# A change to a kernel

A Trainium2 kernel in raw Bass. Each change is traced through the code before it is run; then its result is given, and at the end why.

## The inputs

From the reference program:

~~~python
kernel_name = 'mk_prb_d1_jaxref_r8_15db8b'
_drawn_inputs = setup_inputs
def setup_inputs(seed: int=0):
    np.random.seed(seed)
    _w = jnp.asarray
    def _L0_attn_setup():
        import jax, jax.numpy as jnp
        import numpy as np
        B, S, D, H = (4, 256, 128, 16)
        DK = D // H
        def apply_rope(x, pos, inv_freq):
            sincos = pos[:, :, None].astype(jnp.float32) * inv_freq
            sin = jnp.repeat(jnp.sin(sincos), 2, axis=-1)[:, None]
            cos = jnp.repeat(jnp.cos(sincos), 2, axis=-1)[:, None]
            x_rot = jnp.stack([-x[..., 1::2], x[..., ::2]], axis=-1).reshape(x.shape)
            return x * cos + x_rot * sin
        key = jax.random.key(seed)
        ks = jax.random.split(key, 5)
        scale = 1.0 / np.sqrt(D)
        x = jax.random.normal(ks[0], (B, S, D), dtype=jnp.float32)
        W_q = jax.random.normal(ks[1], (D, D), dtype=jnp.float32) * scale
        W_k = jax.random.normal(ks[2], (D, D), dtype=jnp.float32) * scale
        W_v = jax.random.normal(ks[3], (D, D), dtype=jnp.float32) * scale
        W_o = jax.random.normal(ks[4], (D, D), dtype=jnp.float32) * scale
        return {'x': x, 'W_q': W_q, 'W_k': W_k, 'W_v': W_v, 'W_o': W_o}
    _L0_attn_in = _L0_attn_setup()
    def _L0_ffn_setup():
        import jax, jax.numpy as jnp
        import numpy as np
        E, K, D, F = (8, 2, 128, 512)
        EPS = 1e-06
        B, S = (2, 128)
        key = jax.random.key(seed)
        ks = jax.random.split(key, 6)
        s_in = 1.0 / np.sqrt(D)
        s_mid = 1.0 / np.sqrt(F)
        return {'x': jax.random.normal(ks[0], (B, S, D), dtype=jnp.float32), 'Wg': jax.random.normal(ks[1], (D, E), dtype=jnp.float32) * s_in, 'gamma': jnp.ones((E, D), dtype=jnp.float32), 'beta': jnp.zeros((E, D), dtype=jnp.float32), 'W1': jax.random.normal(ks[2], (E, D, F), dtype=jnp.float32) * s_in, 'b1': jnp.zeros((E, F), dtype=jnp.float32), 'W2': jax.random.normal(ks[3], (E, F, D), dtype=jnp.float32) * s_mid, 'b2': jnp.zeros((E, D), dtype=jnp.float32)}
    _L0_ffn_in = _L0_ffn_setup()
    _d = {'L0_attn_x': _L0_attn_in['x'], 'L0_attn_W_q': _L0_attn_in['W_q'], 'L0_attn_W_k': _L0_attn_in['W_k'], 'L0_attn_W_v': _L0_attn_in['W_v'], 'L0_attn_W_o': _L0_attn_in['W_o'], 'L0_ffn_Wg': _L0_ffn_in['Wg'], 'L0_ffn_gamma': _L0_ffn_in['gamma'], 'L0_ffn_beta': _L0_ffn_in['beta'], 'L0_ffn_W1': _L0_ffn_in['W1'], 'L0_ffn_b1': _L0_ffn_in['b1'], 'L0_ffn_W2': _L0_ffn_in['W2'], 'L0_ffn_b2': _L0_ffn_in['b2']}
    _x0 = _d['L0_attn_x']
    _d['L0_attn_x'] = jax.random.normal(jax.random.fold_in(jax.random.key(seed), 1), (4, 1024, 128), dtype=_x0.dtype)
    del _x0
    return _d
def setup_inputs(seed=0):
    import zlib
    import numpy as np
    out = dict(_drawn_inputs(seed))
    spreads = {'L0_ffn_gamma': (1.0, 0.2),
     'L0_ffn_beta': (0.0, 0.316),
     'L0_ffn_b1': (0.0, 0.319),
     'L0_ffn_b2': (0.0, 0.1)}
    factors = {}
    for name, (base, spread) in spreads.items():
        noise = np.random.default_rng([zlib.crc32(name.encode()), seed]).standard_normal(out[name].shape)
        drawn = base * np.exp(spread * noise) if base else spread * noise
        out[name] = jnp.asarray(drawn.astype(out[name].dtype))
    for name, factor in factors.items():
        out[name] = (out[name] * factor).astype(out[name].dtype)
    return out
~~~

## The kernel

This version passes the check below. Parts that the changes do not touch are left out, as marked.

~~~python
import math
from contextlib import ExitStack
import numpy as np
import concourse.bass as bass
from concourse import mybir
F32 = mybir.dt.float32
F32R = mybir.dt.float32r
BF16 = mybir.dt.bfloat16
I32 = mybir.dt.int32
U32 = mybir.dt.uint32
ALU = mybir.AluOpType
ACT = mybir.ActivationFunctionType
AX = mybir.AxisListType
P = 128
B, S, D = 4, 1024, 128
H, DK = 16, 8
E, F = 8, 512
T = B * S // P
TB = S // P
CH = 512
KB = S // P
FC = F // P
VW = DK + 1
QUADS = H // 4 * B
PER_QUAD = 2 * KB
PER_BATCH = 4 * PER_QUAD
STEPS = B * PER_BATCH
UNITS = 4
COPIES = 4
HIGH_BITS = -4096
ROPE_ORDER = ((0, 0), (0, 1), (1, 1), (1, 0))
SLOT_TILES = 72
TILE_BUFFERS = 4
SCATTER_LAG = TILE_BUFFERS + 2
NAME_FROM = 5
FIRST_ROW = 2 * TB * NAME_FROM
GROUP = 8
GROUPS = 2 * T // GROUP
W_LEN = F + F + FC + 2 + D
W2_AT, B1_AT, GA_AT, BE_AT, B2_AT = F, 2 * F, 2 * F + FC, 2 * F + FC + 1, 2 * F + FC + 2
LATE_E = 4
SCALE = 1.0 / math.sqrt(DK)
SAFE = 60.0
SWAPPED = [i ^ 1 for i in range(32)]
WO_AT, COLUMNS_AT = 3, 5
TURN_AT = {6: (1, 0), 7: (1, 1), 9: (2, 0), 11: (2, 1), 13: (3, 0), 15: (3, 1)}
VALUES_AT = {7 + k: (1 + k // 4, k % 4) for k in range(4 * (B - 1))}
TOP_AT = {4: 0, 11: 1, 15: 2, 19: 3}
XH_AT = 18
ROUTE_AT, RANKS_AT, PLACE_AT, SLOTS_AT = 20, 21, 23, 24
MARK_AT = {27 + 2 * g: g for g in range(GROUPS)}
INVERT_AT = {30 + 2 * g: g for g in range(GROUPS)}
TOKENS_AT = 46
PLAIN_AT = {46 + 2 * r: (1, r) for r in range(4)}
PLAIN_AT.update({PER_BATCH * b + 37 + 4 * r: (b + 1, r) for b in range(1, B - 1) for r in range(4)})
SPLIT_AT = {n + 1: piece for n, piece in PLAIN_AT.items()}
SQUARE_AT = {n + 3: piece for n, piece in PLAIN_AT.items()}
PROJECT_AT = {PER_BATCH * (b + 1) + 3 + 2 * h: (b, h) for b in range(B - 1) for h in range(2)}
PROJECT_AT[STEPS - 4] = (B - 1, 0)
FFN_FROM, DENSE_TILES = 54, 0
FREE_STEPS = [n for n in range(FFN_FROM, STEPS) if n not in PLAIN_AT and n not in PROJECT_AT]
FIRST, SECOND, WEIGHTS_AT = {}, {}, {}
used = 0
for t in range(SLOT_TILES):
    FIRST[FREE_STEPS[used]] = t
    used += t < SLOT_TILES - DENSE_TILES
    SECOND[FREE_STEPS[used]] = t - 1
    WEIGHTS_AT[FREE_STEPS[used]] = t + 2
    used += 1
SECOND[FREE_STEPS[used]] = SLOT_TILES - 1
SECOND = {n: t for n, t in SECOND.items() if t >= 0}
WEIGHTS_AT = {n: t for n, t in WEIGHTS_AT.items() if t < SLOT_TILES}
LEAVES_BANK = [n for n in SECOND if n not in FIRST and n % KB]
NORM_AT = {min(n for n in LEAVES_BANK if n >= max(m for m in SQUARE_AT if SQUARE_AT[m][0] == b) + 1): b
           for b in range(1, B)}
FLAG_AT = {min(m for m in LEAVES_BANK if m >= n + 2): b for n, b in NORM_AT.items()}
BRANCH_AT = 61
LOAD_AT = max(SECOND) + 2
MERGE_AT = {LOAD_AT + 8 + 5 * b: b for b in range(B)}
def bank_uses():
    count, use = [0, 0], {}
    def take(k, *piece):
        count[k] += 1
        use[piece] = count[k]
    take(0, "turn", 0, 0)
    take(1, "turn", 0, 1)
    take(0, "norm", 0)
    take(0, "bound", 0)
    for n in range(STEPS):
        if n == WO_AT:
            take(0, "wo")
        if n == COLUMNS_AT:
            take(1, "rows")
        if n in TURN_AT:
            take(0, "turn", *TURN_AT[n])
        if n in VALUES_AT:
            take(1, "values", *VALUES_AT[n])
        if n == RANKS_AT:
            take(1, "ranks")
        if n == min(INVERT_AT):
            take(1, "tokens")
        if n in PLAIN_AT:
            take(0, "plain", *PLAIN_AT[n])
        if n in NORM_AT:
            take(0, "norm", NORM_AT[n])
        if n in FLAG_AT:
            take(0, "bound", FLAG_AT[n])
        if n in PROJECT_AT:
            take(0, "out", *PROJECT_AT[n])
        if n == FFN_FROM - 1:
            take(1, "tile", 0)
        if n in FIRST:
            if FIRST[n] + 1 < SLOT_TILES:
                take(1, "tile", FIRST[n] + 1)
            take(0, "one", FIRST[n])
        if n in SECOND:
            take(1, "two", SECOND[n])
    take(0, "out", B - 1, 1)
    return use
USE = bank_uses()
def build(nc, x_d, wq_d, wk_d, wv_d, wo_d, wg_d, gamma_d, beta_d, w1_d, b1_d, w2_d, b2_d, cos_d, sin_d, const_d,
          out_d):
    ctx = ExitStack()
    with ctx:
        def sb(name, shape, dt=F32):
            return ctx.enter_context(nc.sbuf_tensor(name, shape, dt))
        def sem(name):
            return ctx.enter_context(nc.semaphore(name))
        xh_d = nc.dram_tensor("normed", [T * P, D], F32, kind="Internal").ap()
        y_d = nc.dram_tensor("token_out", [FIRST_ROW + 2 * T * P, D], F32, kind="Internal").ap()
        x = sb("x", [P, T, D])
        xn = sb("xn", [P, T, D])
        xnT = sb("xnT", [P, T * P])
        v9 = sb("v9", [P, B, KB, H, VW])
        ring = sb("ring", [P, UNITS, 2, CH])
        hl = sb("hl", [P, 2, 2, S])
        stack = [[sb(f"{s}{k}", [P, S]) for s in ("qs", "ks")] for k in range(2)]
        w_all = sb("w_all", [P, E, W_LEN])
# ... lines 139 to 142 left out
        place_mark = [marks[:, k * GROUP * P:(k + 1) * GROUP * P].rearrange("p (i c) -> p i c", i=GROUP)
                      for k in range(2)]
        tile_mark = marks[:, 2 * GROUP * P:2 * GROUP * P + GROUP * SLOT_TILES].rearrange("p (i c) -> p i c", i=GROUP)
        named_at = 3 * GROUP * P
        named = [marks[:, named_at + k * 2 * GROUP * SLOT_TILES:named_at + (k + 1) * 2 * GROUP * SLOT_TILES]
                 .rearrange("p (i v c) -> p i v c", i=GROUP, v=2) for k in range(2)]
        w_tile = [xn_flat[:, k * W_LEN:(k + 1) * W_LEN] for k in range(3)]
        work = sb("work", [P, 18 * P])
        xt = [work[:, k * P:(k + 1) * P] for k in range(TILE_BUFFERS)]
        ys = [work[:, (TILE_BUFFERS + k) * P:(TILE_BUFFERS + k + 1) * P] for k in range(TILE_BUFFERS)]
        xsT = [work[:, k * P:(k + 1) * P] for k in (8, 9)]
        hT = [work[:, (10 + FC * k) * P:(10 + FC * (k + 1)) * P].rearrange("p (c n) -> p c n", c=FC) for k in range(2)]
        cnt = work[:, 0:4 * T * E].rearrange("p (a t e) -> p a t e", a=4, e=E)
        pick = work[:, 4 * T * E:6 * T * E].rearrange("p (a t e) -> p a t e", a=2, e=E)
# ... lines 157 to 161 left out
        ident, before = const[:, 0:P], const[:, P:2 * P]
# ... lines 163 to 204 left out
        flag_f = sb("flag_f", [1, B + 1])
# ... lines 206 to 209 left out
        sc = [ctx.enter_context(nc.psum_tensor(f"sc{k}", [P, 2 * CH], F32)) for k in range(2)]
        acc = [ctx.enter_context(nc.psum_tensor(f"acc{k}", [P, CH], F32)) for k in range(2)]
        bank = [ctx.enter_context(nc.psum_tensor(f"bank{k}", [P, CH], F32)) for k in range(2)]
# ... lines 213 to 223 left out
        bank_full = [sem(f"bank_full{k}") for k in range(2)]
        bank_taken = [sem(f"bank_taken{k}") for k in range(2)]
# ... lines 226 to 232 left out
        base_ok, w_ok, merged, out_ok = (sem(n) for n in ("base_ok", "w_ok", "merged", "out_ok"))
        y_home = [sem(f"y_home{b}") for b in range(B)]
        xt_in = [sem(f"xt_in{k}") for k in range(TILE_BUFFERS)]
        y_out = [sem(f"y_out{k}") for k in range(TILE_BUFFERS)]
# ... lines 237 to 239 left out
        def wait(eng, s, value):
            if value > 0:
                eng.wait_ge(s, value)
        def body_steps(b):
            return range(PER_BATCH * b - 1, PER_BATCH * (b + 1) - 1)
        @block.sync
        def _(sp):
# ... lines 247 to 253 left out
            def load_stack(q, cols, landed):
                g = q % 4
                for s in range(2):
                    for c in range(COPIES):
                        part = c // 2 if s == 0 else c % 2
                        sp.dma_start(stack[q % 2][s][c:P:COPIES, cols], hl[32 * g:32 * g + 32, s, part, cols]
                                     ).then_inc(landed, 16)
            sp.wait_ge(low_ok, 2)
            load_stack(0, slice(0, CH), first_in)
            sp.wait_ge(low_ok, 4)
            load_stack(0, slice(CH, S), stack_in[0])
            load_stack(1, slice(0, S), stack_in[1])
            sp.dma_start(rows[0:32, :], b1_d.rearrange("e (c p) -> (e c) p", p=P)).then_inc(rows_in, 16)
            sp.dma_start(rows[32:40, :], gamma_d).then_inc(rows_in, 16)
            sp.dma_start(rows[40:48, :], beta_d).then_inc(rows_in, 16)
            for e in range(E):
                sp.dma_start(w_all[:, e, 0:F], w1_d[e]).then_inc(exp_in, 16)
                sp.dma_start(w_all[:, e, W2_AT:W2_AT + F].rearrange("p (c d) -> p c d", c=FC),
                             w2_d[e].rearrange("(c p) d -> p c d", p=P)).then_inc(exp_in, 16)
                sp.dma_start(w_all[:, e, B2_AT:B2_AT + D], b2_d[e:e + 1, :].to_broadcast([P, D])).then_inc(exp_in, 16)
            def load_outputs():
                sp.wait_ge(w_ok, SLOT_TILES)
                for k in range(TILE_BUFFERS):
                    sp.wait_ge(y_out[k], 16 * SLOT_TILES // TILE_BUFFERS)
                for b in range(B):
                    at = FIRST_ROW + 2 * S * b
                    sp.dma_start(y_in[b], y_d[at:at + 2 * S, :].rearrange("(p c) d -> p (c d)", p=P)
                                 ).then_inc(y_home[b], 16)
            def store_max(q):
                b = q // 4
                sp.wait_ge(m_split[b], q % 4 + 1)
                for j in range(4):
                    for i in range(2):
                        sp.dma_start(shift[32 * j + i:32 * j + i + 1, :].rearrange("o (q c) -> o q c", c=P),
                                     mrow[TB * j:TB * (j + 1), 1 + i, :]).then_inc(m_in[b], 16)
            for b in range(B):
                sp.wait_ge(flag_ok, b + 1)
                fast = sp.value_load(flag[0:1, b:b + 1], min_val=0, max_val=1)
                for n in body_steps(b):
                    q, step = (n + 1) // PER_QUAD, (n + 1) % PER_QUAD
                    if step == 0:
                        with sp.If(fast == 0):
                            store_max(q)
                    if step == (2 if (q + 1) % 4 else 8) and 1 <= q < QUADS - 1:
                        sp.wait_ge(low_ok, 4 * ((q + 1) // 4 + 1))
                        sp.wait_ge(s_mm, 2 * PER_QUAD * q)
                        load_stack(q + 1, slice(0, S), stack_in[(q + 1) % 2])
                    if n == XH_AT:
                        for later in range(B):
                            sp.wait_ge(xh_ok, TB * (later + 1))
                            sp.dma_start(xh_d[S * later:S * (later + 1), :].rearrange("(t p) d -> p t d", p=P),
                                         xn[:, TB * later:TB * (later + 1), :]).then_inc(xh_out, 16)
                    if n == LOAD_AT:
                        load_outputs()
            for b in range(B):
                sp.wait_ge(merged, b + 1)
                for h in range(2):
                    t = TB * b + 4 * h
                    sp.wait_ge(bank_taken[0], USE["out", b, h])
                    sp.dma_start(out_d[b].rearrange("(p t) d -> p t d", t=TB)[:, 4 * h:4 * h + 4, :],
                                 x[:, t:t + 4, :]).then_inc(out_ok, 16)
            sp.wait_ge(out_ok, 16 * 2 * B)
        @block.gpsimd
        def _(pool):
# ... lines 318 to 333 left out
            for t in range(T):
                if t % 4 == 0:
                    b, h = t // TB, t // 4 % 2
                    pool.wait_ge(bank_taken[1 if t == 4 else 0], USE["turn", b, h])
                nc.gpsimd.tensor_scalar(xn[:, t, :], xn[:, t, :], small[:, 7, t:t + 1], None, ALU.mult
                                        ).then_inc(xh_ok, 1)
# ... lines 340 to 343 left out
            for t in range(SLOT_TILES + SCATTER_LAG):
                if t < SLOT_TILES:
                    if t >= TILE_BUFFERS:
                        pool.wait_ge(bank_taken[1], USE["tile", t - TILE_BUFFERS])
                    pool.indirect_dma_start(out=xt[t % TILE_BUFFERS], out_offset=None, in_=xh_d[:, :],
                                            in_offset=bass.IndirectOffsetOnAxis(ap=token[:, 0, t:t + 1], axis=0)
                                            ).then_inc(xt_in[t % TILE_BUFFERS], 16)
                if TILE_BUFFERS <= t < TILE_BUFFERS + T // 4:
                    for base in range(4 * (t - TILE_BUFFERS), 4 * (t - TILE_BUFFERS) + 4):
                        nc.gpsimd.tensor_scalar(x[:, base, :], x[:, base, :], small[:, 13, base:base + 1],
                                                small[:, 14, base:base + 1], ALU.mult, ALU.add).then_inc(base_ok, 1)
                if t >= SCATTER_LAG:
                    done = t - SCATTER_LAG
                    pool.wait_ge(bank_taken[1], USE["two", done])
                    pool.indirect_dma_start(out=y_d[:, :], in_=ys[done % TILE_BUFFERS], in_offset=None,
                                            out_offset=bass.IndirectOffsetOnAxis(ap=token[:, 1, done:done + 1], axis=0)
                                            ).then_inc(y_out[done % TILE_BUFFERS], 16)
        @block.tensor
        def _(pe):
            def enter_bank(k, *piece):
                wait(pe, bank_taken[k], USE[piece] - 1)
            pe.wait_ge(const_in, 16)
            pe.wait_ge(wqk_in, 32)
# ... lines 367 to 371 left out
            def turn(b, h):
                if b == 0:
                    pe.wait_ge((xn_dve, xn_act)[h], 4)
                else:
                    pe.wait_ge(xn_pool, TB * (b - 1) + 4 * (h + 1))
                k = h if b == 0 else 0
                enter_bank(k, "turn", b, h)
                for u in range(4):
                    last = nc.tensor.transpose(bank[k][:, u * P:(u + 1) * P], xn[:, TB * b + 4 * h + u, :], ident)
                last.then_inc(bank_full[k], 1)
            def xnT_is_there(b, h):
                pe.wait_ge(bank_taken[1 if (b, h) == (0, 1) else 0], USE["turn", b, h])
            def values_of(dst, b, m):
                for u in range(2):
                    t = TB * b + 2 * m + u
                    last = nc.tensor.matmul(dst[:, u * (D + E):(u + 1) * (D + E)], xnT[:, t * P:(t + 1) * P],
                                            wvg[:, :], start=True, stop=True)
                return last
            def values(b, m):
                xnT_is_there(b, m // 2)
                enter_bank(1, "values", b, m)
                values_of(bank[1], b, m).then_inc(bank_full[1], 1)
            def project_qk(dst, b, c, k):
                return nc.tensor.matmul(dst, wT[:, k, :], xnT[:, b * S + c * CH:b * S + (c + 1) * CH], start=True,
                                        stop=True)
            def plain(b, r):
                c, s = ROPE_ORDER[r]
                enter_bank(0, "plain", b, r)
                project_qk(bank[0][:, :], b, c, 2 * s).then_inc(bank_full[0], 1)
            def head_norms(b):
                enter_bank(0, "norm", b)
                pe.wait_ge(sq_ok, 4 * b + 4)
                for r in range(4):
                    c, s = ROPE_ORDER[r]
                    j = 32 * (2 * s + c)
                    last = nc.tensor.matmul(bank[0][j:j + 32, :], head_of[:, :], square[b][r], start=True, stop=True)
                last.then_inc(bank_full[0], 1)
            def check_bound(b):
                enter_bank(0, "bound", b)
                nc.tensor.transpose(bank[0][0:1, 0:P], norms[:, :], ident).then_inc(bank_full[0], 1)
            turn(0, 0)
            turn(0, 1)
# ... lines 414 to 464 left out
            def weigh(n):
                qh, kb = n // KB, n % KB
                b, g = qh // 8, qh // 2 % 4
                if kb == 0:
                    wait(pe, acc_out, qh - 1)
                pe.wait_ge(e_ok, 2 * n + 2)
                for j in range(4):
                    last = nc.tensor.matmul(acc[qh % 2][32 * j:32 * j + VW, :], v9[:, b, kb, 4 * g + j, :],
                                            ring[:, (2 * n + j // 2) % UNITS, j % 2, :],
                                            start=(kb == 0), stop=(kb == KB - 1))
                last.then_inc(pv_mm, 1)
            def turn_wo():
                pe.wait_ge(wo_sorted, 1)
                enter_bank(0, "wo")
                nc.tensor.transpose(bank[0][:, 0:D], wo_by_head[:, :], ident).then_inc(bank_full[0], 1)
            def turn_rows():
                pe.wait_ge(rows_in, 48)
                enter_bank(1, "rows")
                nc.tensor.transpose(bank[1][:, 0:48], rows[0:48, :], ident[0:48, 0:48]).then_inc(bank_full[1], 1)
            def ranks():
                pe.wait_ge(pick_ok, 1)
                enter_bank(1, "ranks")
                nc.tensor.matmul(bank[1][:, 0:T * E], before, cnt[:, 0, :, :], start=True, stop=True)
                nc.tensor.matmul(bank[1][:, T * E:2 * T * E], ones[:, :], cnt[:, 0, :, :], start=True, stop=True
                                 ).then_inc(bank_full[1], 1)
            def invert(g):
                pe.wait_ge(mark_ok, g + 1)
                if g == 0:
                    enter_bank(1, "tokens")
                for i in range(GROUP):
                    last = nc.tensor.matmul(bank[1][:, 0:2 * SLOT_TILES], place_mark[g % 2][:, i, :],
                                            named[g % 2][:, i, :, :].rearrange("p v c -> p (v c)"),
                                            start=(g == 0 and i == 0), stop=(g == GROUPS - 1 and i == GROUP - 1))
                last.then_inc(mark_mm if g < GROUPS - 1 else bank_full[1], 1)
            def tile_in(t):
                pe.wait_ge(xt_in[t % TILE_BUFFERS], 16 * (t // TILE_BUFFERS + 1))
                enter_bank(1, "tile", t)
                nc.tensor.transpose(bank[1][:, 0:P], xt[t % TILE_BUFFERS], ident).then_inc(bank_full[1], 1)
            def layer_one(t):
                pe.wait_ge(w_ok, t + 1)
                pe.wait_ge(bank_taken[1], USE["tile", t])
                enter_bank(0, "one", t)
                for c in range(FC):
                    last = nc.tensor.matmul(bank[0][:, c * P:(c + 1) * P], w_tile[t % 3][:, c * P:(c + 1) * P],
                                            xsT[t % 2], start=True, stop=True)
                last.then_inc(bank_full[0], 1)
            def layer_two(t):
                pe.wait_ge(bank_taken[0], USE["one", t])
                enter_bank(1, "two", t)
                for c in range(FC):
                    last = nc.tensor.matmul(bank[1][:, 0:D], hT[t % 2][:, c, :],
                                            w_tile[t % 3][:, W2_AT + c * D:W2_AT + (c + 1) * D],
                                            start=(c == 0), stop=(c == FC - 1))
                last.then_inc(bank_full[1], 1)
            def project_out(b, h):
                pe.wait_ge(oT_ok, 2 * b + h + 1)
                enter_bank(0, "out", b, h)
                for i in range(4):
                    last = nc.tensor.matmul(bank[0][:, i * D:(i + 1) * D],
                                            oT[:, h * CH + i * P:h * CH + (i + 1) * P], woT[:, :], start=True,
                                            stop=True)
                last.then_inc(bank_full[0], 1)
            def aside(n):
                if n == WO_AT:
                    turn_wo()
                if n == COLUMNS_AT:
                    turn_rows()
                if n in TURN_AT:
                    turn(*TURN_AT[n])
                if n in VALUES_AT:
                    values(*VALUES_AT[n])
                if n == RANKS_AT:
                    ranks()
                if n in INVERT_AT:
                    invert(INVERT_AT[n])
                if n in PLAIN_AT:
                    plain(*PLAIN_AT[n])
                if n in PROJECT_AT:
                    project_out(*PROJECT_AT[n])
                if n == FFN_FROM - 1:
                    tile_in(0)
                if n in FIRST:
                    if FIRST[n] + 1 < SLOT_TILES:
                        tile_in(FIRST[n] + 1)
                    layer_one(FIRST[n])
                if n in SECOND:
                    layer_two(SECOND[n])
                if n in NORM_AT:
                    head_norms(NORM_AT[n])
                if n in FLAG_AT:
                    check_bound(FLAG_AT[n])
            def attend(b, slow):
                following = None
                for n in body_steps(b):
                    q = (n + 1) // PER_QUAD
                    if n + 1 == 0:
                        pe.wait_ge(first_in, 16 * 2 * COPIES)
                        if slow:
                            pe.wait_ge(stack_in[0], 16 * 2 * COPIES)
                    elif n + 1 == 4:
                        pe.wait_ge(stack_in[0], 16 * 2 * COPIES)
                    elif (n + 1) % PER_QUAD == 0:
                        pe.wait_ge(stack_in[q % 2], 16 * 2 * COPIES * (q // 2 + 1))
                    if slow and (n + 1) % PER_QUAD == 0:
                        maxima(q)
                    for u in range(2):
                        wait(pe, e_ok, 2 * n + u + 1)
                        scores(n + 1, u, slow)
# ... lines 573 to 576 left out
                    if n >= 0:
                        if n % PER_BATCH == 0 and n > 0:
                            pe.wait_ge(v_ok, 4 * (n // PER_BATCH))
                        weigh(n)
                        aside(n)
                    if not slow and n == PER_BATCH * b + BRANCH_AT and b + 1 < B:
                        following = flag_of(b + 1)
                return following
            def flag_of(b):
                pe.wait_ge(flag_ok, b + 1)
                return pe.value_load(flag[0:1, b:b + 1], min_val=0, max_val=1)
            def batches(b, fast):
                with pe.If(fast == 1):
                    following = attend(b, False)
                    if b + 1 < B:
                        batches(b + 1, following)
                with pe.Else():
                    for later in range(b, B):
                        attend(later, True)
# ... lines 596 to 599 left out
        def _(act):
# ... lines 601 to 609 left out
            for s in range(2):
                nc.scalar.copy(wT[:, 2 * s, :], ps[:, s, :]).then_inc(wT_ok, 1)
                two = ps[:, s, :].rearrange("p (i r) -> p i r", r=2)
                rot = wT[:, 2 * s + 1, :].rearrange("p (i r) -> p i r", r=2)
                nc.scalar.copy(rot[:, :, 0], two[:, :, 1]).then_inc(wT_ok, 1)
                nc.scalar.copy(rot[:, :, 1], two[:, :, 0]).then_inc(wT_ok, 1)
            act.wait_ge(wv_tr, 1)
            nc.scalar.copy(wvg[:, 0:D], acc[1][:, 0:D]).then_inc(wvg_ok, 1)
            act.wait_ge(ln_ok, 1)
            for t in range(4, TB):
                nc.scalar.activation(xn[:, t, :], x[:, t, :], ACT.Identity, scale=small[:, 6, t:t + 1],
                                     bias=small[:, 8, t:t + 1]).then_inc(xn_act, 1)
            act.wait_ge(bank_full[1], USE["turn", 0, 1])
            nc.scalar.copy(xnT[:, CH:2 * CH], bank[1][:, :]).then_inc(bank_taken[1], 1)
            for r in range(4):
                act.wait_ge(proj, r + 1)
# ... lines 626 to 633 left out
            for n in range(STEPS):
                for u in range(2):
                    act.wait_ge(s_mm, 2 * n + u + 1)
                    nc.scalar.activation(ring[:, (2 * n + u) % UNITS, :, :],
                                         sc[u][:, :].rearrange("p (h c) -> p h c", h=2),
                                         ACT.Exp, scale=SCALE).then_inc(e_ok, 1)
                if n in SQUARE_AT:
                    b, r = SQUARE_AT[n]
# ... lines 642 to 647 left out
        def _(v):
            chain = [0]
            def link(ins):
                chain[0] += 1
                ins.then_inc(dve, 1)
                v.wait_ge(dve, chain[0])
            def bank_is_full(k, *piece):
                v.wait_ge(bank_full[k], USE[piece])
            nc.vector.memset(ones[:, :], 1.0).then_inc(ones_ok, 1)
            v.wait_ge(const_in, 16)
            nc.vector.tensor_copy(head_of[:, :], head_row).then_inc(head_ok, 1)
            def rsqrt(src, dst, ts, done=None):
# ... lines 660 to 665 left out
                for k in range(3):
# ... lines 667 to 669 left out
                    if k == 2 and done is not None:
                        last.then_inc(done, 1)
                    else:
                        link(last)
            def moments(b):
                v.wait_ge(x_in[b], 16)
                for t in range(TB * b, TB * (b + 1)):
                    last = nc.vector.bn_stats(stats[:, t, :], x[:, t, :])
                link(last)
                for t in range(TB * b, TB * (b + 1)):
                    last = nc.vector.bn_aggr(mv[:, t, :], stats[:, t, :])
                link(last)
            def factors(ts):
                link(nc.vector.tensor_scalar(small[:, 9, ts], mv[:, ts, 1], 1e-5, None, ALU.add))
                rsqrt(9, 6, ts)
                nc.vector.scalar_tensor_tensor(out=small[:, 8, ts], in0=mv[:, ts, 0], scalar=-1.0,
                                               in1=small[:, 6, ts], op0=ALU.mult, op1=ALU.mult).then_inc(ln_ok, 1)
            def split_high(r):
                c, s = ROPE_ORDER[r]
                at = slice(c * CH, (c + 1) * CH)
                return nc.vector.tensor_scalar(hl[:, s, 0, at].bitcast(I32), turned[r % 2][:, :].bitcast(I32),
                                               HIGH_BITS, None, ALU.bitwise_and)
            def bound(b):
                bank_is_full(0, "norm", b)
                nc.vector.reduce_max(norms[:, :], bank[0][:, :], AX.X).then_inc(bank_taken[0], 1)
            def decide(b):
                bank_is_full(0, "bound", b)
                of_rows = bank[0][0:1, 0:P].rearrange("o (s c h) -> o s c h", s=2, c=2)
                for k in range(2):
                    last = nc.vector.reduce_max(norm_b[:, k, :], of_rows[:, k, :, 0:H].rearrange("o c h -> o h c"), AX.X)
                last.then_inc(bank_taken[0], 1)
                v.wait_ge(bank_taken[0], USE["bound", b])
                link(nc.vector.tensor_tensor(norm_b[:, 2, :], norm_b[:, 0, :], norm_b[:, 1, :], ALU.mult))
                link(nc.vector.reduce_max(flag_f[:, B:B + 1], norm_b[:, 2, :], AX.X))
                if b == 0:
                    link(nc.vector.tensor_scalar(flag_f[:, 0:1], flag_f[:, B:B + 1], (SAFE / SCALE) ** 2, None,
                                                 ALU.is_le))
                else:
                    link(nc.vector.scalar_tensor_tensor(out=flag_f[:, b:b + 1], in0=flag_f[:, B:B + 1],
                                                        scalar=(0.0 if b == 1 else (SAFE / SCALE) ** 2), in1=flag_f[:, b - 1:b],
                                                        op0=ALU.is_le, op1=ALU.mult))
                nc.vector.tensor_copy(flag[:, b:b + 1], flag_f[:, b:b + 1]).then_inc(flag_ok, 1)
            moments(0)
            factors(slice(0, TB))
            v.wait_ge(ln_ok, 1)
            for t in range(4):
                nc.vector.tensor_scalar(xn[:, t, :], x[:, t, :], small[:, 6, t:t + 1], small[:, 8, t:t + 1],
                                        ALU.mult, ALU.add).then_inc(xn_dve, 1)
            bank_is_full(0, "turn", 0, 0)
            nc.vector.tensor_copy(xnT[:, 0:CH], bank[0][:, :]).then_inc(bank_taken[0], 1)
            v.wait_ge(rope_in, 32)
            for r in range(4):
                c, s = ROPE_ORDER[r]
                at = slice(c * CH, (c + 1) * CH)
                v.wait_ge(proj, r + 1)
                wait(v, low_ok, r - 1)
                nc.vector.tensor_tensor(rotated[:, :], sc[r % 2][:, CH:2 * CH], sin[:, at], ALU.mult)
                v.wait_ge(sq_ok, r + 1)
                nc.vector.tensor_tensor(turned[r % 2][:, :], sc[r % 2][:, 0:CH], cos[:, at], ALU.mult
                                        ).then_inc(rope_out, 1)
                v.wait_ge(rope_out, r + 1)
# ... lines 731 to 762 left out
            def tail(qh):
                g, half = qh // 2 % 4, qh % 2
                v.wait_ge(pv_mm, KB * (qh + 1))
                nc.vector.transpose(blocks[:, :, :].rearrange("p q r -> p (q r)"), acc[qh % 2][:, :]
                                    ).then_inc(acc_out, 1)
                v.wait_ge(acc_out, qh + 1)
                link(nc.vector.reciprocal(rec[:, :], blocks[:, :, DK]))
                link(nc.vector.tensor_tensor(att[:, half, :, DK * g:DK * (g + 1)], blocks[:, :, 0:DK],
                                             rec[:, :].unsqueeze(2).to_broadcast([P, H, DK]), ALU.mult))
                if g == 3:
                    nc.vector.transpose(oT[:, half * CH:(half + 1) * CH],
                                        att[:, half, :, :].rearrange("p q r -> p (q r)")).then_inc(oT_ok, 1)
            def take_wo():
                bank_is_full(0, "wo")
                nc.vector.tensor_copy(woT[:, :], bank[0][:, 0:D]).then_inc(bank_taken[0], 1)
            def take_rows():
                bank_is_full(1, "rows")
                nc.vector.tensor_copy(w_all[:, :, B1_AT:B1_AT + FC],
                                      bank[1][:, 0:32].rearrange("p (e c) -> p e c", e=E))
                nc.vector.tensor_copy(w_all[:, :, GA_AT], bank[1][:, 32:40])
                nc.vector.tensor_copy(w_all[:, :, BE_AT], bank[1][:, 40:48]).then_inc(bank_taken[1], 1)
            def take_turned(b, h):
                bank_is_full(0, "turn", b, h)
                at = b * S + h * CH
                nc.vector.tensor_copy(xnT[:, at:at + CH], bank[0][:, :]).then_inc(bank_taken[0], 1)
            def take_values(b, m):
                t = TB * b + 2 * m
                bank_is_full(1, "values", b, m)
                src = bank[1][:, 0:2 * (D + E)].rearrange("p (t c) -> p t c", t=2)
                nc.vector.tensor_copy(v9[:, b, 2 * m:2 * m + 2, :, 0:DK],
                                      src[:, :, 0:D].rearrange("p t (h d) -> p t h d", h=H)).then_inc(v_ok, 1)
                nc.vector.tensor_copy(score[:, t:t + 2, :], src[:, :, D:D + E]).then_inc(bank_taken[1], 1)
            def tops(b):
                if b > 0:
                    v.wait_ge(bank_taken[1], USE["values", b, 3])
                for t in range(TB * b, TB * (b + 1)):
                    last = nc.vector.max(top[:, t, :], score[:, t, :])
                link(last)
                for t in range(TB * b, TB * (b + 1)):
                    last = nc.vector.max_index(topi[:, t, :], top[:, t, :], score[:, t, :])
                link(last)
            def route():
                nc.vector.tensor_tensor(small[:, 0, :], top[:, :, 1], top[:, :, 0], ALU.subtract).then_inc(gap_ok, 1)
                link(nc.vector.tensor_copy(topf[:, :, :], topi[:, :, 0:2]))
                for k in range(2):
                    link(nc.vector.tensor_tensor(pick[:, k, :, :], iota_e.unsqueeze(1).to_broadcast([P, T, E]),
                                                 topf[:, :, k:k + 1].to_broadcast([P, T, E]), ALU.is_equal))
                nc.vector.tensor_tensor(cnt[:, 0, :, :], pick[:, 0, :, :], pick[:, 1, :, :], ALU.add
                                        ).then_inc(pick_ok, 1)
            def take_ranks():
                bank_is_full(1, "ranks")
                nc.vector.tensor_copy(rank[:, :, :, :], bank[1][:, :].rearrange("p (a t e) -> p a t e", a=2, e=E)
                                      ).then_inc(bank_taken[1], 1)
            def gates():
                v.wait_ge(gate_exp, 1)
                e, w1, w2, ws = small[:, 1, :], small[:, 2, :], small[:, 3, :], small[:, 4, :]
                link(nc.vector.tensor_scalar(w2, e, 1.0, None, ALU.add))
                link(nc.vector.reciprocal(w1, w2))
                link(nc.vector.tensor_tensor(w2, e, w1, ALU.mult))
                link(nc.vector.tensor_tensor(ws, w1, w2, ALU.add))
                link(nc.vector.tensor_tensor(small[:, 11, :], ws, small[:, 6, :], ALU.mult))
                nc.vector.tensor_tensor(small[:, 14, :], ws, small[:, 8, :], ALU.mult)
                nc.vector.tensor_scalar(small[:, 13, :], small[:, 11, :], 1.0, None, ALU.add).then_inc(ws_ok, 1)
            def place():
                v.wait_ge(bank_taken[1], USE["ranks",])
                link(nc.vector.tensor_copy(cnt[:, 1, :, :], rank[:, 1, :, :]))
                a, far = 1, 1
# ... lines 830 to 867 left out
            def halves_of_slots():
                v.wait_ge(slot_ok, 2)
                both = slot[:, :, :].rearrange("p k t -> p (k t)").bitcast(I32)
                nc.vector.tensor_scalar(slot_i[:, 0, :], both, 7, None, ALU.arith_shift_right)
                link(nc.vector.tensor_scalar(slot_i[:, 1, :], both, P - 1, None, ALU.bitwise_and))
                link(nc.vector.tensor_copy(slot_hl[:, :, :], slot_i[:, :, :]))
# ... lines 874 to 888 left out
            def tokens():
                bank_is_full(1, "tokens")
                nc.vector.tensor_copy(names[:, :, :], bank[1][:, 0:2 * SLOT_TILES].rearrange("p (v c) -> p v c", v=2)
                                      ).then_inc(bank_taken[1], 1)
                v.wait_ge(bank_taken[1], USE["tokens",])
                row, pair = names[:, 0, :], names[:, 1, :]
                nc.vector.scalar_tensor_tensor(out=unused[:, 0, :], in0=row, scalar=0.0, in1=iota_t[:, 0:SLOT_TILES],
# ... lines 896 to 909 left out
            def take_plain(b, r):
                c = ROPE_ORDER[r][0]
                at = slice(c * CH, (c + 1) * CH)
                bank_is_full(0, "plain", b, r)
                nc.vector.tensor_tensor(turned[r % 2][:, :], bank[0][:, :], cos[:, at], ALU.mult)
                nc.vector.stream_shuffle(rotated[:, :], bank[0][:, :], SWAPPED).then_inc(bank_taken[0], 1)
            def split(b, r):
                c, s = ROPE_ORDER[r]
                at = slice(c * CH, (c + 1) * CH)
                v.wait_ge(bank_taken[0], USE["plain", b, r])
                link(nc.vector.tensor_tensor(rotated[:, :], rotated[:, :], sin[:, at], ALU.mult))
                nc.vector.tensor_tensor(turned[r % 2][:, :], turned[r % 2][:, :], rotated[:, :], ALU.add
# ... lines 922 to 928 left out
            def add_out(b, h):
                t = TB * b + 4 * h
                bank_is_full(0, "out", b, h)
                v.wait_ge(base_ok, t + 4)
                nc.vector.tensor_tensor(x[:, t:t + 4, :], bank[0][:, :].rearrange("p (t d) -> p t d", t=4),
                                        x[:, t:t + 4, :], ALU.add).then_inc(bank_taken[0], 1)
            def weights(t):
                e = v.value_load(owner[0:1, t:t + 1], min_val=0, max_val=E - 1)
                if t >= 3:
                    v.wait_ge(bank_taken[1], USE["two", t - 3])
                nc.vector.tensor_copy(w_tile[t % 3], w_all[:, bass.ds(e, 1), :].rearrange("p o w -> p (o w)")
                                      ).then_inc(w_ok, 1)
            def columns(t):
                bank_is_full(1, "tile", t)
                v.wait_ge(w_ok, t + 1)
                nc.vector.tensor_scalar(xsT[t % 2], bank[1][:, 0:P], w_tile[t % 3][:, GA_AT:GA_AT + 1],
                                        w_tile[t % 3][:, BE_AT:BE_AT + 1], ALU.mult, ALU.add
                                        ).then_inc(bank_taken[1], 1)
            def relu(t):
                bank_is_full(0, "one", t)
                for c in range(FC):
                    last = nc.vector.tensor_scalar(hT[t % 2][:, c, :], bank[0][:, c * P:(c + 1) * P],
                                                   w_tile[t % 3][:, B1_AT + c:B1_AT + c + 1], 0.0, ALU.add, ALU.max)
                last.then_inc(bank_taken[0], 1)
            def rows_out(t):
                bank_is_full(1, "two", t)
                wait(v, y_out[t % TILE_BUFFERS], 16 * (t // TILE_BUFFERS))
                nc.vector.tensor_tensor(ys[t % TILE_BUFFERS], bank[1][:, 0:D], w_tile[t % 3][:, B2_AT:B2_AT + D], ALU.add
                                        ).then_inc(bank_taken[1], 1)
            def merge(b):
                v.wait_ge(y_home[b], 16)
# ... lines 960 to 970 left out
            def aside(n):
                if n % KB == 0 and n > 0:
                    tail(n // KB - 1)
                if n == WO_AT:
# ... lines 975 to 986 left out
                    take_ranks()
                if n == PLACE_AT:
                    gates()
                if n == SLOTS_AT:
                    place()
                    halves_of_slots()
                if n in MARK_AT:
                    mark(MARK_AT[n])
                if n == TOKENS_AT:
                    tokens()
                if n in PLAIN_AT:
                    take_plain(*PLAIN_AT[n])
                if n in PROJECT_AT:
                    add_out(*PROJECT_AT[n])
                if n == FFN_FROM - 1:
                    v.wait_ge(exp_in, 16 * 3 * E)
                    v.wait_ge(owner_ok, 1)
                    weights(0)
                    columns(0)
                    weights(1)
                if n in FIRST:
                    if FIRST[n] + 1 < SLOT_TILES:
                        columns(FIRST[n] + 1)
                    relu(FIRST[n])
                if n in SECOND:
                    rows_out(SECOND[n])
                if n in WEIGHTS_AT:
                    weights(WEIGHTS_AT[n])
                if n in SPLIT_AT:
                    split(*SPLIT_AT[n])
                if n in NORM_AT:
                    bound(NORM_AT[n])
                if n in FLAG_AT:
                    decide(FLAG_AT[n])
                if n in MERGE_AT:
                    merge(MERGE_AT[n])
            for b in range(B):
                v.wait_ge(flag_ok, b + 1)
                fast = v.value_load(flag[0:1, b:b + 1], min_val=0, max_val=1)
                for n in body_steps(b):
                    if (n + 1) % PER_QUAD == 0:
                        with v.If(fast == 0):
                            maxima((n + 1) // PER_QUAD)
                    if n >= 0:
                        aside(n)
            tail(2 * QUADS - 1)
            add_out(B - 1, 1)
def positions():
    return np.arange(S).reshape(P, TB).T.reshape(S)
def rope_tables():
    inv_freq = (np.float32(1.0) / np.power(np.float32(10000.0), np.arange(0, DK, 2, dtype=np.float32)
                                           / np.float32(DK))).astype(np.float32)
    angle = positions().astype(np.float32)[None, :] * np.tile(np.repeat(inv_freq, 2), H)[:, None]
    sign = np.where(np.arange(P) % 2 == 0, np.float32(-1.0), np.float32(1.0))[:, None]
    return np.cos(angle).astype(np.float32), sign * np.sin(angle).astype(np.float32)
def constants():
    c = np.zeros((P, 5 * P + 2 * T), np.float32)
    i = np.arange(P)
    c[:, 0:P] = np.eye(P)
    c[:, P:2 * P] = i[:, None] < i[None, :]
    c[:, 2 * P:2 * P + H] = (i[:, None] // DK) == np.arange(H)[None, :]
    c[:, 3 * P:3 * P + E] = np.arange(E)
    c[:, 3 * P + E:3 * P + E + SLOT_TILES + 2] = np.arange(SLOT_TILES + 2)
    c[:, 4 * P - 1] = i + NAME_FROM
    c[:, 4 * P:5 * P] = i[None, :]
    c[:, 5 * P:5 * P + 2 * T] = (2 * np.arange(T)[None, :] + np.arange(2)[:, None]).reshape(1, 2 * T)
    return c
INPUTS = ["L0_attn_x", "L0_attn_W_q", "L0_attn_W_k", "L0_attn_W_v", "L0_attn_W_o", "L0_ffn_Wg", "L0_ffn_gamma",
          "L0_ffn_beta", "L0_ffn_W1", "L0_ffn_b1", "L0_ffn_W2", "L0_ffn_b2"]
def kernel(**inputs):
# ... lines 1057 to 1063 left out
    for name, a in given:
        arrays[name] = a
        args.append(nc.dram_tensor(name, a.shape, mybir.dt.from_np(a.dtype), kind="ExternalInput").ap())
    args.append(nc.dram_tensor("out", (B, S, D), F32, kind="ExternalOutput").ap())
# ... lines 1068 to 1070 left out
~~~

## The check

Each version is built for the chip and then run in the instruction-level simulator with its race detector on. The run must end, and the outputs must be finite and agree with the reference within bounds. A version can fail by a data race, a semaphore race, a deadlock, NaN or inf, wrong values, a read of memory that it has not written, or a refusal by the build. The simulator fills memory that was never written with NaN and refuses most reads of bytes that still belong to an earlier tile.

## Change 1, to the kernel above

~~~diff
--- before.py
+++ after.py
@@ -29,7 +29,7 @@
 COPIES = 4
 HIGH_BITS = -4096
 ROPE_ORDER = ((0, 0), (0, 1), (1, 1), (1, 0))
-SLOT_TILES = 72
+SLOT_TILES = 71
 TILE_BUFFERS = 4
 SCATTER_LAG = TILE_BUFFERS + 2
 NAME_FROM = 5
@@ -57,26 +57,32 @@
 SQUARE_AT = {n + 3: piece for n, piece in PLAIN_AT.items()}
 PROJECT_AT = {PER_BATCH * (b + 1) + 3 + 2 * h: (b, h) for b in range(B - 1) for h in range(2)}
 PROJECT_AT[STEPS - 4] = (B - 1, 0)
-FFN_FROM, DENSE_TILES = 54, 0
+LONG_IN = range(24, 62)
+FFN_FROM = 54
 FREE_STEPS = [n for n in range(FFN_FROM, STEPS) if n not in PLAIN_AT and n not in PROJECT_AT]
+TWO_STEPS = (((0, FC), None), (None, (0, FC)))
+THREE_STEPS = (((0, 3), None), ((3, FC), (0, 2)), (None, (2, FC)))
 FIRST, SECOND, WEIGHTS_AT = {}, {}, {}
 used = 0
 for t in range(SLOT_TILES):
-    FIRST[FREE_STEPS[used]] = t
-    used += t < SLOT_TILES - DENSE_TILES
-    SECOND[FREE_STEPS[used]] = t - 1
-    WEIGHTS_AT[FREE_STEPS[used]] = t + 2
-    used += 1
-SECOND[FREE_STEPS[used]] = SLOT_TILES - 1
-SECOND = {n: t for n, t in SECOND.items() if t >= 0}
-WEIGHTS_AT = {n: t for n, t in WEIGHTS_AT.items() if t < SLOT_TILES}
+    n = FREE_STEPS[used]
+    wide = n > PER_BATCH and n % PER_BATCH in LONG_IN and FREE_STEPS[used + 1] == n + 1
+    for one, two in THREE_STEPS if wide else TWO_STEPS:
+        if one:
+            FIRST[FREE_STEPS[used]] = (t, *one)
+        if two and t > 0:
+            SECOND[FREE_STEPS[used]] = (t - 1, *two)
+        used += 1
+    if t + 2 < SLOT_TILES:
+        WEIGHTS_AT[FREE_STEPS[used - 1]] = t + 2
+SECOND[FREE_STEPS[used]] = (SLOT_TILES - 1, 0, FC)
 LEAVES_BANK = [n for n in SECOND if n not in FIRST and n % KB]
 NORM_AT = {min(n for n in LEAVES_BANK if n >= max(m for m in SQUARE_AT if SQUARE_AT[m][0] == b) + 1): b
            for b in range(1, B)}
 FLAG_AT = {min(m for m in LEAVES_BANK if m >= n + 2): b for n, b in NORM_AT.items()}
 BRANCH_AT = 61
 LOAD_AT = max(SECOND) + 2
-MERGE_AT = {LOAD_AT + 8 + 5 * b: b for b in range(B)}
+MERGE_AT = {LOAD_AT + 4 + 3 * b: b for b in range(B)}
 def bank_uses():
     count, use = [0, 0], {}
     def take(k, *piece):
@@ -110,11 +116,15 @@
         if n == FFN_FROM - 1:
             take(1, "tile", 0)
         if n in FIRST:
-            if FIRST[n] + 1 < SLOT_TILES:
-                take(1, "tile", FIRST[n] + 1)
-            take(0, "one", FIRST[n])
+            t, c0, c1 = FIRST[n]
+            if c0 == 0:
+                if t + 1 < SLOT_TILES:
+                    take(1, "tile", t + 1)
+                take(0, "one", t)
         if n in SECOND:
-            take(1, "two", SECOND[n])
+            t, c0, c1 = SECOND[n]
+            if c0 == 0:
+                take(1, "two", t)
     take(0, "out", B - 1, 1)
     return use
 USE = bank_uses()
@@ -274,7 +284,7 @@
             def load_outputs():
                 sp.wait_ge(w_ok, SLOT_TILES)
                 for k in range(TILE_BUFFERS):
-                    sp.wait_ge(y_out[k], 16 * SLOT_TILES // TILE_BUFFERS)
+                    sp.wait_ge(y_out[k], 16 * len(range(k, SLOT_TILES, TILE_BUFFERS)))
                 for b in range(B):
                     at = FIRST_ROW + 2 * S * b
                     sp.dma_start(y_in[b], y_d[at:at + 2 * S, :].rearrange("(p c) d -> p (c d)", p=P)
@@ -500,22 +510,26 @@
                 pe.wait_ge(xt_in[t % TILE_BUFFERS], 16 * (t // TILE_BUFFERS + 1))
                 enter_bank(1, "tile", t)
                 nc.tensor.transpose(bank[1][:, 0:P], xt[t % TILE_BUFFERS], ident).then_inc(bank_full[1], 1)
-            def layer_one(t):
-                pe.wait_ge(w_ok, t + 1)
-                pe.wait_ge(bank_taken[1], USE["tile", t])
-                enter_bank(0, "one", t)
-                for c in range(FC):
+            def layer_one(t, c0, c1):
+                if c0 == 0:
+                    pe.wait_ge(w_ok, t + 1)
+                    pe.wait_ge(bank_taken[1], USE["tile", t])
+                    enter_bank(0, "one", t)
+                for c in range(c0, c1):
                     last = nc.tensor.matmul(bank[0][:, c * P:(c + 1) * P], w_tile[t % 3][:, c * P:(c + 1) * P],
                                             xsT[t % 2], start=True, stop=True)
-                last.then_inc(bank_full[0], 1)
-            def layer_two(t):
-                pe.wait_ge(bank_taken[0], USE["one", t])
-                enter_bank(1, "two", t)
-                for c in range(FC):
+                if c1 == FC:
+                    last.then_inc(bank_full[0], 1)
+            def layer_two(t, c0, c1):
+                if c0 == 0:
+                    pe.wait_ge(bank_taken[0], USE["one", t])
+                    enter_bank(1, "two", t)
+                for c in range(c0, c1):
                     last = nc.tensor.matmul(bank[1][:, 0:D], hT[t % 2][:, c, :],
                                             w_tile[t % 3][:, W2_AT + c * D:W2_AT + (c + 1) * D],
                                             start=(c == 0), stop=(c == FC - 1))
-                last.then_inc(bank_full[1], 1)
+                if c1 == FC:
+                    last.then_inc(bank_full[1], 1)
             def project_out(b, h):
                 pe.wait_ge(oT_ok, 2 * b + h + 1)
                 enter_bank(0, "out", b, h)
@@ -544,11 +558,12 @@
                 if n == FFN_FROM - 1:
                     tile_in(0)
                 if n in FIRST:
-                    if FIRST[n] + 1 < SLOT_TILES:
-                        tile_in(FIRST[n] + 1)
-                    layer_one(FIRST[n])
+                    t, c0, c1 = FIRST[n]
+                    if c0 == 0 and t + 1 < SLOT_TILES:
+                        tile_in(t + 1)
+                    layer_one(t, c0, c1)
                 if n in SECOND:
-                    layer_two(SECOND[n])
+                    layer_two(*SECOND[n])
                 if n in NORM_AT:
                     head_norms(NORM_AT[n])
                 if n in FLAG_AT:
@@ -706,7 +721,7 @@
                                                  ALU.is_le))
                 else:
                     link(nc.vector.scalar_tensor_tensor(out=flag_f[:, b:b + 1], in0=flag_f[:, B:B + 1],
-                                                        scalar=(0.0 if b == 1 else (SAFE / SCALE) ** 2), in1=flag_f[:, b - 1:b],
+                                                        scalar=(0.0 if b == 3 else (SAFE / SCALE) ** 2), in1=flag_f[:, b - 1:b],
                                                         op0=ALU.is_le, op1=ALU.mult))
                 nc.vector.tensor_copy(flag[:, b:b + 1], flag_f[:, b:b + 1]).then_inc(flag_ok, 1)
             moments(0)
@@ -1005,11 +1020,15 @@
                     columns(0)
                     weights(1)
                 if n in FIRST:
-                    if FIRST[n] + 1 < SLOT_TILES:
-                        columns(FIRST[n] + 1)
-                    relu(FIRST[n])
+                    t, c0, c1 = FIRST[n]
+                    if c0 == 0 and t + 1 < SLOT_TILES:
+                        columns(t + 1)
+                    if c1 == FC:
+                        relu(t)
                 if n in SECOND:
-                    rows_out(SECOND[n])
+                    t, c0, c1 = SECOND[n]
+                    if c1 == FC:
+                        rows_out(t)
                 if n in WEIGHTS_AT:
                     weights(WEIGHTS_AT[n])
                 if n in SPLIT_AT:
~~~

### Trace

1. Hunks in order.
 - `SLOT_TILES = 71`: widths of names, owner, token, marks; loop counts on every engine.
 - Schedule: `LONG_IN`, `TWO_STEPS`, `THREE_STEPS`; `FIRST` and `SECOND` now hold (t, c0, c1); `MERGE_AT` becomes `LOAD_AT + 4 + 3 * b`.
 - `bank_uses`: takes a bank only when `c0 == 0`.
 - `load_outputs`: count per `y_out[k]`.
 - PE `layer_one` and `layer_two`: waits at `c0 == 0`, increments at `c1 == FC`; `bank[0]`, `bank[1]`.
 - PE `aside`: unpacks the tuples.
 - `decide`: forced 0.0 moves from b == 1 to b == 3.
 - Vector `aside`: `columns` at `c0 == 0`, `relu` and `rows_out` at `c1 == FC`.

2. Are 71 tiles enough? 8192 token-expert pairs fill 64 tiles when packed; eight experts with up to 127 unused rows each give at most (8192 + 8·127)/128 = 71.9, so 71 tiles suffice. The constants row `np.arange(SLOT_TILES + 2)` shrinks with it. The placement code is partly left out.

3. The schedule by hand. `PER_BATCH` = 64, `STEPS` = 256. `PLAIN_AT` holds 46, 48, 50, 52, then 101, 105, 109, 113, 165, 169, 173, 177. `PROJECT_AT` holds 67, 69, 131, 133, 195, 197, 252.
 - t0..t5 use 54..65, t6 uses 66 and 68, t7..t15 use 70..87.
 - t16 at 88 (88 % 64 = 24) is wide: 88, 89, 90. t17..t19 are wide to 99. t20 at 100 finds 102 next, so it is narrow: 100, 102. t21: 103, 104, 106; t22: 107, 108, 110; t23: 111, 112, 114; t24..t27: 115..126. That is 11 wide tiles.
 - t28: 127, 128; t29: 129, 130; t30: 132, 134; t31..t39: 135..152.
 - t40..t43: 153..164; t44: 166..168; t45: 170..172; t46: 174..176; t47..t50: 178..189. That is 11 more.
 - t51: 190, 191; t52: 192, 193; t53: 194, 196; t54..t62: 198..215; t63 at 216 (216 % 64 = 24) through t70 are wide: 216..239. That is 8 more.
 Cross-check: used = 2·71 + 30 = 172; `FREE_STEPS[172]` = 54 + 172 + 14 skipped steps = 240. So `SECOND[240] = (70, 0, FC)`.

4. Do the split matmuls keep bank order? For t24: step 115 issues `tile_in(25)` and chunks 0..2 of `layer_one(24)`; 116 issues chunk 3 with the increment, then chunks 0 and 1 of `layer_two(23)`; 117 finishes chunks 2 and 3. `bank_uses` takes tile 25, one 24, two 23 in that order. At t21 step 105 falls inside, with `plain` on `bank[0]`; one 21 was completed at 104, and `relu(21)` releases it at 104 before `take_plain` at 105. The open group of two 20 lies in `bank[1]`, which nobody else enters at 105. No other `start=True` clears its bits, which is what the Trainium skill's PSUM page demands of an open accumulation group.

5. Are operand buffers free? `columns(t + 1)` overwrites `xsT[(t + 1) % 2]`, last read by `layer_one(t - 1)`; the preceding `relu(t - 1)` passed `bank_is_full(0, "one", t - 1)`, so those reads are complete. `relu(t)` overwrites `hT[t % 2]`, last read by `layer_two(t - 2)`, closed by `rows_out(t - 2)` waiting on `bank_is_full(1, "two", t - 2)`. `weights(t + 2)` replaces slot (t − 1) % 3 behind `v.wait_ge(bank_taken[1], USE["two", t - 3])`, with its own index t + 2 giving two t − 1; `rows_out(t - 1)` comes just before in the same `aside`.

6. The derived flag steps. b = 1: last square at 55, norm 57, flag 59, branch 61. b = 2: last square 116, norm 117, flag 123 (120 % 8 = 0 excludes 120), branch 125. b = 3: last square 180, norm 183, flag 186, branch 189. All are in `SECOND` and not in `FIRST`, and each flag precedes its branch, so the value loads can be met.

7. `y_out` counts: k = 0, 1, 2 own 18 tiles, k = 3 owns 17. The waits are 288, 288, 288, 272, equal to what the scatters post. The old quotient would give 284; that gap is closed by `len(range(k, SLOT_TILES, TILE_BUFFERS))`.

8. Forced slow batch: only batch 3 takes it. PE reaches it through `batches(2, ...)` and then `batches(3, following)`, whose Else runs `attend(3, True)`. Sync and Vector read the same `flag[0:1, 3:4]`. The slow body itself is partly left out.

9. Does every merge step exist? `LOAD_AT` = 240 + 2 = 242, so `MERGE_AT` = {246: 0, 249: 1, 252: 2, 255: 3}. The Vector loop runs `for n in body_steps(b)`, with `range(PER_BATCH * b - 1, PER_BATCH * (b + 1) - 1)`; for b = 3 that is range(191, 255), last n = 254. `aside(n)` is therefore never called with 255. After the loop come only `tail(2 * QUADS - 1)` and `add_out(B - 1, 1)`, printed without a gap. In the earlier version the last `SECOND` step was 212, `LOAD_AT` 214, and the merges fell at 222, 227, 232, 237, all inside the loop.

10. What follows? `merge(3)` is never issued. Sync ends with `for b in range(B): sp.wait_ge(merged, b + 1)`, needing 4 at b = 3. The body of `merge` is partly left out; with one increment per merge, as the per-batch wait values indicate, `merged` stops at 3. The first three batches get their stores, then Sync waits at 4 for ever. `out_ok` can never reach 128. If the count were met otherwise, batch 3 would be stored without its feed-forward part, hence wrong.

11. Earlier hazards: `load_outputs` at 242 lies in Sync's range and its waits are met. The aliasing of `y_in` is in left-out lines. Steps 4 to 8 show no race before the end.

12. Forecast: the split schedule itself holds, but the stretched schedule puts the last merge at step 255, one past the last Vector step. The missing increment of `merged` leaves Sync waiting on every schedule, so a hang ranks first; wrong values are the lesser alternative.

Verdict before the run: it deadlocks (chance of passing: 4 in 100).

### Result

The version deadlocked.

~~~text
DeadlockException: Deadlock detected!
simulate(): machine quiescent with 5 timeline(s) still parked — deadlock:
  The program has branches, so an instruction said to be still to come may never run.
  Core 0: SP is stuck at I-533 (EventSemaphore, just before kernel.py:323): merged (Sem164) is 3 and must be >= 4. Everything found on this core that adds to it has run; DVE I-28305 (TensorScalarPtr, kernel.py:980) is the last in program order.
  Core 0: DVE is stuck at I-28327 (EventSemaphore, just after kernel.py:948): barrier_Pool_Activation_PE_DVE_SP_release (Sem97) is 0 and must be >= 1. PL I-28332 (EventSemaphore) would add 4, but comes 1 instruction after I-28331, where PL is stuck.
  Core 0: ACT is stuck at I-28323 (EventSemaphore, just after kernel.py:652): barrier_Pool_Activation_PE_DVE_SP_release (Sem97) is 0 and must be >= 1. PL I-28332 (EventSemaphore) would add 4, but comes 1 instruction after I-28331, where PL is stuck.
  Core 0: PE is stuck at I-28325 (EventSemaphore, just after kernel.py:537): barrier_Pool_Activation_PE_DVE_SP_release (Sem97) is 0 and must be >= 1. PL I-28332 (EventSemaphore) would add 4, but comes 1 instruction after I-28331, where PL is stuck.
  Core 0: PL is stuck at I-28331 (EventSemaphore, just after kernel.py:368): barrier_Pool_Activation_PE_DVE_SP_gather (Sem96) is 3 and must be >= 4. SP I-28328 (Drain, just after kernel.py:323) would add 1, but comes 4 instructions after I-533, where SP is stuck.
~~~

## Trying a fix

Steps 9 and 10 found it: SP stops at `merged` 3, needing 4, because `MERGE_AT` puts `merge(3)` at 255; the other four sit in the closing barrier. Every merge needs a reached step; 244..247 also leave `tail` at 248 before `add_out` at 252.

~~~diff
--- before.py
+++ after.py
@@ -83,5 +83,5 @@
 BRANCH_AT = 61
 LOAD_AT = max(SECOND) + 2
-MERGE_AT = {LOAD_AT + 4 + 3 * b: b for b in range(B)}
+MERGE_AT = {LOAD_AT + 2 + b: b for b in range(B)}
 def bank_uses():
     count, use = [0, 0], {}
~~~

All four merges now precede Vector's last step, 254, so `merged` can reach 4. `load_outputs` at 242 needs Vector only through `rows_out(70)` at 240, so waiting for `y_home` at 244 closes no cycle. As before the change, `merge(3)` precedes `add_out(3, 0)`, with the linked operations of `tail` between them. The left-out merge body and values hidden by the deadlock remain the risk; a pass is likely. Chance of passing: 88 in 100.

The patched version passed the check.

The run confirms that four reached merge steps let Sync finish, with no race or wrong value in this check; the patched version was not run on a chip. It cures the fault and keeps 71 tiles and the three-step schedule. It shortens the distance between merges from three steps to one and starts them two steps earlier. `load_outputs` also needs Vector through `w_ok`, not only through `rows_out(70)`; `weights(70)` comes earlier, at step 233, so there is still no cycle. Issuing the leftover merge between the Vector loop and `tail`, behind a wait for `add_out(3, 0)`, would be another place; that was not run. `MERGE_AT` is still unguarded against a later `LOAD_AT`.

## Why change 1 failed

The rule comes from the code: a merge is issued only if its `MERGE_AT` step is one that the Vector loop visits. Before the change the shorter schedule alone protected these lines; no printed line checks the keys.

A chip would hang as well (not run): the increment is absent from the program, and the Trainium skill's page on hangs lists an unsatisfiable semaphore wait as a cause.

The trace in hindsight. The forecast was right. Step 9 decided it, and step 3's count of 30 wide tiles holds. Step 1's "loop counts on every engine" is too wide: of the printed engine loops only Pool's runs over `SLOT_TILES`, Sync uses it in wait counts, PE and Vector follow the step schedule, and no printed ACT line uses it; the forecast does not rest on this. Step 10 inferred one increment per merge although the body of `merge` is partly left out; the message supports that. Step 8's claim that only batch 3 takes the slow path rested on the data's bound holding for the earlier batches, which the printed lines do not show; the hang does not depend on it. Step 11 left the aliasing of `y_in` open; the patched version passed with no race reported there, but its lines remain unseen.

To carry over. When a change stretches a step schedule whose later events are keyed by formula, compute the largest key and compare it with the last step that the consuming loop visits; a key past the end drops its event and its semaphore increment silently.
